# A change to a kernel

A Trainium2 kernel in raw Bass. Each change is traced through the code before it is run; then its result is given, and at the end why.

## The inputs

The reference program's inputs, by name, type and shape:

~~~text
x: float32 [128, 32, 128]
ctx_1024: float32 [128, 257, 128]
mask_BxS2_bk0: bool [128, 257]
mask_Bx1x1xS2_if1: int32 [128, 1, 1, 257]
L0_xattn_g1: float32 [128]
L0_xattn_b1: float32 [128]
L0_xattn_g2: float32 [128]
L0_xattn_b2: float32 [128]
L0_xattn_Wq: float32 [128, 1024]
L0_xattn_Wkv: float32 [128, 2048]
L0_xattn_Wout: float32 [1024, 128]
L0_attn_W_in: float32 [128, 128]
L0_attn_b_in: float32 [128]
L0_attn_W_gate: float32 [128, 128]
L0_attn_b_gate: float32 [128]
L0_attn_forget_lambda: float32 [128]
L0_ffn_w_gate: float32 [384, 128]
L0_ffn_w_up: float32 [384, 128]
L0_ffn_w_down: float32 [128, 384]
L1_xattn_W_q: float32 [128, 128]
L1_xattn_b_q: float32 [128]
L1_xattn_W_k: float32 [128, 128]
L1_xattn_b_k: float32 [128]
L1_xattn_W_v: float32 [128, 128]
L1_xattn_b_v: float32 [128]
L1_xattn_W_o: float32 [128, 128]
L1_xattn_b_o: float32 [128]
L1_attn_W_qkv: float32 [128, 384]
L1_attn_b_qkv: float32 [384]
L1_attn_W_proj: float32 [128, 128]
L1_attn_b_proj: float32 [128]
L1_ffn_gate_w: float32 [16, 128]
L1_ffn_w_gate_up: float32 [16, 128, 128]
L1_ffn_w_down: float32 [16, 64, 128]
L1_ffn_shared_w_gate: float32 [352, 128]
L1_ffn_shared_w_up: float32 [352, 128]
L1_ffn_shared_w_down: float32 [128, 352]
L1_ffn_shared_gate_w: float32 [1, 128]
~~~

## The kernel

This version passes the check below. Parts that the changes do not touch are left out, as marked.

~~~python
from contextlib import ExitStack
import numpy as np
import concourse.bass as bass
from concourse import mybir
F32 = mybir.dt.float32
BF16 = mybir.dt.bfloat16
F32R = mybir.dt.float32r
U8 = mybir.dt.uint8
I32 = mybir.dt.int32
ALU = mybir.AluOpType
ACT = mybir.ActivationFunctionType
AX = mybir.AxisListType
ABSMAX = bass.bass_isa.ReduceOp.absmax
ds = bass.ds
P = 128
B, L, D = 128, 32, 128
N_CTX = 257
# ... lines 18 to 21 left out
CHUNKS = TOK // CH
# ... lines 23 to 140 left out
def setup(k, io):
    nc = k.nc
    keep = k.keep
    sb = lambda name, shape, dt=F32: keep.enter_context(nc.sbuf_tensor(name, shape, dt))
# ... lines 145 to 175 left out
    with ExitStack() as stack:
# ... lines 177 to 195 left out
        stats_ready = k.sem("x_stats_ready")
# ... lines 197 to 368 left out
def xattn0_inputs(k, io, stack):
# ... lines 370 to 372 left out
    with ExitStack() as st:
# ... lines 374 to 384 left out
        with nc.Block() as block:
# ... lines 386 to 429 left out
            def _(act):
                act.sem_inc(copied, 2)
                with act.Fori(0, CHUNKS // 2) as g:
                    c = g * 2
                    for u in range(2):
                        act.wait_ge(turned, c + (u + 3))
                        nc.scalar.activation(k.latT[:, ds((c + u) * CH, CH)], bank[u][:], ACT.Identity, bias=k.b2c,
                                             scale=k.g2c).then_inc(copied, 1)
# ... lines 438 to 450 left out
def xattn0(k, io):
    nc = k.nc
    with ExitStack() as stack:
        xattn0_inputs(k, io, stack)
        sb = lambda name, shape, dt=F32: stack.enter_context(nc.sbuf_tensor(name, shape, dt))
        psum = lambda name: stack.enter_context(nc.psum_tensor(name, [P, CH], F32))
        sem = k.sem
# ... lines 458 to 465 left out
        bias = sb("a_bias", [P, 8, KEYS0])
# ... lines 467 to 489 left out
        x_stats_ready = sem("a_x_stats_ready")
# ... lines 491 to 498 left out
        with nc.Block() as block:
# ... lines 500 to 531 left out
            def _(pool):
# ... lines 533 to 536 left out
                nc.gpsimd.memset(bias[:, :, 2 * P:2 * P + L], 0.0).then_inc(zeroed, 1)
                spread = lambda a: a[:].unsqueeze(1).broadcast_to([P, 2, D])
                def step(g, j):
# ... lines 540 to 552 left out
                    if b == 3 and live(g, j, 8):
# ... lines 554 to 564 left out
                        nc.gpsimd.tensor_scalar(bias[:, slots, 0:2 * P], kept[:, u, :, 0:2 * P], NEG0, -NEG0, ALU.mult, ALU.add)
                        nc.gpsimd.tensor_scalar(bias[:, slots, KEYS0 - 1:KEYS0], kept[:, u, :, 2 * P:N_CTX], NEG0, -NEG0,
# ... lines 567 to 569 left out
            def _(dve):
                def mask(g, j, grp):
# ... lines 572 to 575 left out
                    nc.vector.tensor_tensor_reduce(
                        out=neg[:, grp, :], in0=score_ps[grp % 2][:, 0:KEYS0], in1=bias[:, n, :], scale=-DH0 ** -0.5,
                        scalar=3.4e38, op0=ALU.add, op1=ALU.min, accum_out=nmax[:, par, grp:grp + 1]).then_inc(masked, 1)
                def step(g, j):
# ... lines 580 to 632 left out
                    if b == 0 and live(g, j, -1):
                        wait_apart(k, dve, x_added, t)
                        tile_stats(k, t - 1).then_inc(x_stats_ready, 1)
                dve.wait_ge(zeroed, 1)
                run_steps(dve, step, LEAD, LAG)
                dve.wait_ge(x_stats_ready, TILES)
            @block.scalar
            def _(act):
                def exp(g, j, grp):
                    s, par = g * 8 + j, (j + 1) % 2
                    act.wait_ge(masked, s * 4 + (5 + grp))
                    nc.scalar.activation(prob[:, par, grp, :], neg[:, grp, :], ACT.Exp, bias=nmax[:, par, grp:grp + 1],
                                         scale=-1.0, accum_out=rsum[:, par, grp:grp + 1]).then_inc(exped, 1)
                def normalise(g, j, grp):
                    part = prob[:, (j + 1) % 2, grp, 0:2 * P]
                    return nc.scalar.activation(part, part, ACT.Copy, scale=rinv[:, (j + 1) % 2, grp:grp + 1])
# ... lines 649 to 703 left out
                        wait(pe, probT_ready[2], s)
                    for grp in range(GROUPS):
                        last = nc.tensor.transpose(turn_ps[kt][:, grp * P:(grp + 1) * P],
                                                   prob[:, j % 2, grp, kt * P:(kt + 1) * P], k.ident[:])
                    last.then_inc(turned[kt], 1)
                def turn_tails(g, j):
                    pe.wait_ge(tail_prob_ready, g * 8 + j + 1)
                    wait_apart(k, pe, probT_ready[0], g * 8 + j + 1)
                    for i in range(2):
                        last = nc.tensor.transpose(turn_ps[0][:, i * P:(i + 1) * P], prob_tail[:, j % 2, i].rearrange("p f n -> p (f n)"), k.ident[:])
                    last.then_inc(turned[2], 1)
                def values(g, j, kt):
                    s = g * 8 + j
                    pe.wait_ge(probT_ready[kt], s + 1)
                    if kt == 0:
                        wait(pe, oT_ready, s)
                    for half in range(2):
                        nc.tensor.matmul(out_ps[:, half, 0:2 * P], xn[:, j, kt, :], probT[:, kt, half * 2 * P:(half + 1) * 2 * P],
                                         start=(kt == 0), stop=False)
                def tail_values(g, j):
                    s = g * 8 + j
                    pe.wait_ge(probT_ready[2], s + 1)
                    if j % 4 == 0:
                        pe.wait_ge(tail_loaded[j // 4], (g + 1) * 64)
                    for half in range(2):
                        rows = slice(half * HALF, (half + 1) * HALF)
                        last = nc.tensor.matmul(out_ps[:, half, 0:2 * P], tail[rows, j, :], probT[rows, 2, 0:2 * P], start=False, stop=True)
                    last.then_inc(out_ready, 1)
                def query(g, j):
                    ahead, hg = quarter(j % 4)
                    t = tile_of(g, j)
                    wait(pe, q_copied, (t + ahead) * 4 + hg)
                    for h in range(4):
                        last = nc.tensor.matmul(q_ps[:, h * P:(h + 1) * P], k.A[:, 4 * hg + h, :],
                                                k.latT[:, ds((t + ahead) * P, P)], start=True, stop=True)
                    last.then_inc(q_ready, 1)
                def step(g, j):
                    s, t, u, b = g * 8 + j, tile_of(g, j), j // 4, j % 4
                    here, ahead = live(g, j, 0), live(g, j, 1)
                    if ahead:
                        score(g, j, 0)
                        score(g, j, 1)
                    if here:
                        turn(g, j, 0)
                        turn(g, j, 1)
                    if ahead:
                        score(g, j, 2)
                        score(g, j, 3)
                    if live(g, j, 4 * quarter(b)[0] - b):
                        query(g, j)
                    if b == 0 and live(g, j, -1):
                        pe.wait_ge(oT_ready, s)
                        wait(pe, xnT_ready, s + 3 if live(g, j, 2) else B)
                        for h in range(H):
                            last = nc.tensor.matmul(proj_ps, oT[:, h, :], k.U[:, h, :], start=(h == 0), stop=(h == H - 1))
                        last.then_inc(proj_ready, 1)
                    if here:
                        values(g, j, 0)
                        turn_tails(g, j)
                    if live(g, j, 3):
                        n = (j + 3) % 8
                        pe.wait_ge(xn_ready, s + 4)
                        wait(pe, xnT_ready, s + 3)
                        if b == 0:
                            wait(pe, x_added, t)
                        for kt in range(2):
                            last = nc.tensor.transpose(ctx_ps[:, kt * P:(kt + 1) * P], xn[:, n, kt, :], k.ident[:])
                        last.then_inc(ctx_turned, 1)
                    if here:
                        values(g, j, 1)
                        tail_values(g, j)
                run_steps(pe, step, LEAD, LAG)
    k.xattn0_weights.close()
def rglru0(k, io):
    nc = k.nc
    with ExitStack() as stack:
        sb = lambda name, shape: stack.enter_context(nc.sbuf_tensor(name, shape, F32))
        psum = lambda name: stack.enter_context(nc.psum_tensor(name, [P, CH], F32))
        sem = k.sem
        yT = sb("r_yT", [P, TOK])
# ... lines 784 to 789 stand in the diff
        gates_done, gates_read, chain = sem("r_gates_done"), sem("r_gates_read"), sem("r_softplus_chain")
        with nc.Block() as block:
            @block.tensor
            def _(pe):
                with pe.Fori(0, CHUNKS // 2) as g:
                    c = g * 2
                    for u in range(2):
                        pe.wait_ge(gates_read, c + (u + 1))
                        y = yT[:, ds((c + u) * CH, CH)]
                        nc.tensor.matmul(in_ps[u][:], k.w_in[:], y, start=True, stop=True)
                        nc.tensor.matmul(rec_ps[u][:], k.w_gate[:], y, start=True, stop=True).then_inc(gates_done, 1)
            @block.scalar
            def _(act):
                act.wait_ge(chain, 1)
                nc.scalar.activation(sp_[:, 1:2], sp_[:, 0:1], ACT.Exp, scale=-1.0).then_inc(chain, 1)
                act.sem_inc(gates_read, 2)
                def gates(c):
                    for u in range(2):
                        act.wait_ge(gates_done, c + (u + 1))
                        cols = ds((c + u) * CH, CH)
                        nc.scalar.activation(gate_in[:, cols], in_ps[u][:], ACT.Sigmoid, bias=k.b_in)
                        nc.scalar.activation(alpha[:, cols], rec_ps[u][:], ACT.Sigmoid, bias=k.b_gate).then_inc(gates_read, 1)
                gates(0)
                with act.Fori(1, CHUNKS // 2) as g:
                    gates(g * 2)
                act.wait_ge(gates_read, CHUNKS + 2)
                act.wait_ge(chain, 17)
                nc.scalar.activation(alpha[:], alpha[:], ACT.Exp, scale=sp_[:, 5:6]).then_inc(gates_read, 1)
                act.wait_ge(gates_read, CHUNKS + 3)
            @block.vector
            def _(dve):
                size, e, q, q2, t, rate = (sp_[:, j:j + 1] for j in range(6))
                nc.vector.scalar_tensor_tensor(size, k.lam, -1.0, k.lam, ALU.mult, ALU.max).then_inc(chain, 1)
                dve.wait_ge(chain, 2)
                nc.vector.tensor_scalar(q, e, 2.0, None, ALU.add).then_inc(chain, 1)
                dve.wait_ge(chain, 3)
                nc.vector.reciprocal(q, q).then_inc(chain, 1)
                dve.wait_ge(chain, 4)
                nc.vector.tensor_tensor(q, q, e, ALU.mult).then_inc(chain, 1)
                dve.wait_ge(chain, 5)
                nc.vector.tensor_tensor(q2, q, q, ALU.mult).then_inc(chain, 1)
                dve.wait_ge(chain, 6)
                nc.vector.tensor_scalar(t, q2, 1.0 / 17, None, ALU.mult).then_inc(chain, 1)
                for n, odd in enumerate((15, 13, 11, 9, 7, 5, 3)):
                    dve.wait_ge(chain, 7 + n)
                    nc.vector.scalar_tensor_tensor(t, t, 1.0 / odd, q2, ALU.add, ALU.mult).then_inc(chain, 1)
                dve.wait_ge(chain, 14)
                nc.vector.scalar_tensor_tensor(t, t, 1.0, q, ALU.add, ALU.mult).then_inc(chain, 1)
                nc.vector.tensor_scalar(q2, k.lam, 0.0, -8.0, ALU.max, ALU.mult).then_inc(chain, 1)
                dve.wait_ge(chain, 16)
                nc.vector.scalar_tensor_tensor(rate, t, -16.0, q2, ALU.mult, ALU.add).then_inc(chain, 1)
# ... lines 841 to 850 stand in the diff
                    for u in range(2):
                        a = alpha[:, ds((c + u) * CH, CH)]
                        pool.wait_ge(rooted, c + (u + 1))
                        nc.gpsimd.tensor_tensor(square[:, u], a, a, ALU.mult).then_inc(squared, 1)
                        pool.wait_ge(scanned, c + (u + 1))
                        nc.gpsimd.tensor_tensor(drive[:, u], gate_in[:, ds((c + u) * CH, CH)], yT[:, ds((c + u) * CH, CH)], ALU.mult)\
# ... lines 857 to 873 stand in the diff
                    nc.vector.tensor_copy(alpha[:, ds((c + u) * CH, CH)].rearrange("p (b l) -> p b l", l=L)[:, :, 0:1],
                                          k.zero[:].unsqueeze(1).broadcast_to([P, CH // L, 1])).then_inc(cleared, 1)
                    dve.wait_ge(rooted, c + (u + 3))
                    dve.wait_ge(drive_ready, c + (u + 1))
                    nc.vector.tensor_tensor(drive[:, u], drive[:, u], beta[:, u], ALU.mult).then_inc(half_driven, 1)
                    dve.wait_ge(half_driven, c + (u + 1))
                    dve.wait_ge(cleared, c + (u + 1))
                    dve.wait_ge(turned, c + (u + 1))
                    nc.vector.tensor_tensor_scan(h[:, u], alpha[:, cols], drive[:, u], 0.0, ALU.mult, ALU.add)\
                        .then_inc(scanned, 1)
                def add(g, u):
                    c = g * 2
                    dve.wait_ge(turned, c + (u + 3))
                    xc = k.x[:, ds((c + u) * CH, CH)]
# ... lines 888 to 910 stand in the diff
                pe.sem_inc(turned, 2)
                with pe.Fori(0, CHUNKS // 2) as g:
                    c = g * 2
                    for u in range(2):
                        pe.wait_ge(scanned, c + (u + 3))
                        pe.wait_ge(added, c + 1)
                        for j in range(4):
                            last = nc.tensor.transpose(hT_ps[u][:, j * P:(j + 1) * P], h[:, u, j * P:(j + 1) * P], k.ident[:])
                        last.then_inc(turned, 1)
def tensor_scale(k, name, stack, maxima, factor=None):
    nc = k.nc
    n = maxima.shape[1]
    q = stack.enter_context(nc.sbuf_tensor(f"{name}_scale", [P, 4, n], F32))
    chain, reduced = k.sem(f"{name}_chain"), k.sem(f"{name}_reduced")
    with nc.Block() as block:
        @block.vector
        def _(dve):
            nc.vector.tensor_reduce(q[:, 0], maxima, AX.X, ALU.max, apply_absolute_value=True).then_inc(chain, 1)
            dve.wait_ge(reduced, 1)
            scaled = 1
            if factor is not None:
                nc.vector.tensor_scalar(q[:, 1], q[:, 1], factor, None, ALU.mult).then_inc(chain, 1)
                scaled = 2
                dve.wait_ge(chain, scaled)
            nc.vector.tensor_scalar(q[:, 2], q[:, 1], 1.0 / QMAX, 1e-12, ALU.mult, ALU.max).then_inc(chain, 1)
            dve.wait_ge(chain, scaled + 1)
            nc.vector.reciprocal(q[:, 3], q[:, 2]).then_inc(chain, 1)
            dve.wait_ge(chain, scaled + 2)
            if factor is not None:
                nc.vector.tensor_scalar(q[:, 3], q[:, 3], factor, None, ALU.mult).then_inc(chain, 1)
                dve.wait_ge(chain, scaled + 3)
        @block.gpsimd
        def _(pool):
            pool.wait_ge(chain, 1)
            nc.gpsimd.partition_all_reduce(q[:, 1], q[:, 0], P, ABSMAX).then_inc(reduced, 1)
            pool.wait_ge(reduced, 1)
    return [(q[:, 2, t:t + 1], q[:, 3, t:t + 1]) for t in range(n)]
def ffn0(k, io):
    nc = k.nc
    with ExitStack() as stack:
        sb = lambda name, shape: stack.enter_context(nc.sbuf_tensor(name, shape, F32))
        sem = k.sem
        yT = sb("f_yT", [P, TOK])
        layer_norm_T(k, "f_ln", yT)
        up, gate = sb("f_up", [P, FB0, TOK]), sb("f_gate", [P, FB0, TOK])
        maxima = sb("f_max", [P, 2, CHUNKS, FB0])
        W = 2 * CH
        ITEMS = FB0 * TOK // W
        part = sb("f_part", [P, 3, W])
        gs_max, o_max = sb("f_gs_max", [P, 1, ITEMS]), sb("f_o_max", [P, 1, ITEMS])
        [(step, inv)] = tensor_scale(k, "f_y", stack, yT[:].unsqueeze(1))
        with ExitStack() as st:
            halves = lambda name, n: st.enter_context(nc.sbuf_tensor(f"f_{name}", [P, 2, n], F32R))
            y, w_up, w_gate = halves("y", TOK), halves("w_up", FF0), halves("w_gate", FF0)
            weights = ((w_up, k.f_up), (w_gate, k.f_gate))
            up_ps, gate_ps = ([st.enter_context(nc.psum_tensor(f"f_{n}{j}", [P, CH], F32)) for j in range(FB0)] for n in ("up", "gate"))
            scaled, y_ready, y_hi, y_lo, w_hi, w_lo = (sem(f"f_{n}") for n in ("y_scaled", "y_ready", "y_hi", "y_lo", "w_hi", "w_lo"))
            done = {"up": sem("f_up_done"), "gate": sem("f_gate_done")}
            copied = {"up": sem("f_up_copied"), "gate": sem("f_gate_copied")}
            maxed = {"up": sem("f_up_maxed"), "gate": sem("f_gate_maxed")}
            sides = (("up", up, up_ps, w_up), ("gate", gate, gate_ps, w_gate))
            with nc.Block() as block:
                @block.scalar
                def _(act):
                    def scale(c):
                        cols = ds(c * CH, CH)
                        nc.scalar.activation(yT[:, cols], yT[:, cols], ACT.Identity, bias=k.rne[:], scale=inv).then_inc(scaled, 1)
                    scale(0)
                    for w, whole in weights:
                        nc.scalar.activation(w[:, HI], whole[:], ACT.Copy).then_inc(w_hi, 1)
                    scale(1)
                    act.sem_inc(copied["gate"], FB0)
                    act.sem_inc(copied["up"], FB0)
                    def upper_half(c):
                        wait_apart(k, act, y_ready, c + 1)
                        nc.scalar.activation(y[:, HI, ds(c * CH, CH)], yT[:, ds(c * CH, CH)], ACT.Copy).then_inc(y_hi, 1)
                    def chunk(c, more):
                        if more:
                            upper_half(c + 1)
                        for n, t, ps, w in sides:
# ... lines 991 to 994 left out
                    with act.Fori(2, CHUNKS) as c:
                        scale(c)
# ... lines 997 to 1002 left out
                def _(dve):
# ... lines 1004 to 1007 left out
                    def chunk(c, more):
                        if more:
# ... lines 1010 to 1050 left out
        with nc.Block() as block:
            @block.scalar
            def _(act):
                def step(n, u):
                    static = isinstance(n, int)
                    if not static or n + 2 < ITEMS:
                        nc.scalar.activation(item(all_gate, n + 2), item(all_gate, n + 2), ACT.Identity, bias=k.rne[:], scale=gate_inv)\
                            .then_inc(g_scaled, 1)
                    if not static or n >= 0:
# ... lines 1060 to 1062 left out
                        nc.scalar.activation(part[:, u, :], item(all_gate, n), ACT.Sigmoid, scale=gate_step).then_inc(sig_ready, 1)
# ... lines 1064 to 1105 left out
        with nc.Block() as block:
            @block.scalar
            def _(act):
                with act.Fori(0, ITEMS // 2) as g:
                    for u in range(2):
                        n = g * 2 + u
                        nc.scalar.activation(item(all_up, n), item(all_up, n), ACT.Identity, bias=k.rne[:], scale=up_inv).then_inc(up_scaled, 1)
                        nc.scalar.activation(item(all_gate, n), item(all_gate, n), ACT.Identity, bias=k.rne[:], scale=gs_inv)\
# ... lines 1114 to 1145 left out
        x_stats_ready, o_scaled, o_quantised, down_done, down_copied, turned, added = (
            sem(f"f_{n}") for n in ("x_stats_ready", "o_scaled", "o_quantised", "down_done", "down_copied", "turned", "added"))
        with nc.Block() as block:
            @block.scalar
            def _(act):
                def scale_o(c):
                    o = up[:, :, ds(c * CH, CH)]
                    nc.scalar.activation(o, o, ACT.Identity, bias=k.rne[:], scale=o_inv).then_inc(o_scaled, 1)
                def two_chunks(c, more):
                    for u in range(2):
                        if more:
                            scale_o(c + (2 + u))
                        act.wait_ge(down_done, c + (u + 1))
                        act.wait_ge(turned, c + (u + 1))
                        nc.scalar.activation(part[:, u, 0:CH], down_ps[u][:], ACT.Copy).then_inc(down_copied, 1)
# ... lines 1161 to 1164 left out
                with act.Fori(0, CHUNKS // 2 - 1) as g:
                    two_chunks(g * 2, True)
                two_chunks(CHUNKS - 2, False)
            @block.vector
            def _(dve):
# ... lines 1170 to 1173 left out
                def two_chunks(c, more):
                    for u in range(2):
                        if more:
                            quantise(c + (2 + u))
                        dve.wait_ge(turned, c + (u + 3))
                        xc = k.x[:, ds((c + u) * CH, CH)]
                        nc.vector.tensor_tensor(xc, turn_ps[u][:], xc, ALU.add).then_inc(added, 1)
                    wait_apart(k, dve, added, c + 3)
                    for j in range(8):
                        last = tile_stats(k, c * 4 + j)
                    last.then_inc(x_stats_ready, 1)
# ... lines 1185 to 1187 left out
                with dve.Fori(0, CHUNKS // 2 - 1) as g:
                    two_chunks(g * 2, True)
                two_chunks(CHUNKS - 2, False)
                dve.wait_ge(x_stats_ready, CHUNKS // 2)
# ... lines 1192 to 1210 left out
def xattn1(k, io):
    nc = k.nc
    sem = k.sem
    with ExitStack() as stack:
        sb = lambda name, shape, dt=F32: stack.enter_context(nc.sbuf_tensor(name, shape, dt))
        q_all = sb("b_q", [P, TOK])
        tailT = sb("b_tailT", [P, B])
        with ExitStack() as st:
# ... lines 1219 to 1226 left out
            with nc.Block() as block:
# ... lines 1228 to 1249 left out
                def _(act):
                    act.sem_inc(copied, 2)
                    with act.Fori(0, CHUNKS // 2) as g:
                        c = g * 2
                        for u in range(2):
                            act.wait_ge(projected, c + (u + 1))
                            nc.scalar.activation(q_all[:, ds((c + u) * CH, CH)], q_ps[u][:], ACT.Identity, bias=k.bq1).then_inc(copied, 1)
# ... lines 1257 to 1267 left out
        bias = sb("b_bias", [P, 8, N_CTX])
# ... lines 1269 to 1295 left out
        x_stats_ready, biased = sem("b_x_stats_ready"), sem("b_biased")
# ... lines 1297 to 1301 left out
        with nc.Block() as block:
# ... lines 1303 to 1330 left out
            def _(pool):
                def step(g, j):
# ... lines 1333 to 1355 left out
                    if b == 3 and live(g, j, 8):
# ... lines 1357 to 1362 left out
                        nc.gpsimd.tensor_scalar(bias[:, slots, :], kept[:, u], NEG1, -NEG1, ALU.mult, ALU.add).then_inc(keys_ready, 1)
                run_steps(pool, step, LEAD)
            @block.vector
            def _(dve):
                def mask(g, j, grp):
# ... lines 1368 to 1372 left out
                    nc.vector.tensor_tensor_reduce(
                        out=neg[:, par, grp, :], in0=score_ps[grp][:, 0:N_CTX], in1=bias[:, n, :], scale=-DH1 ** -0.5,
                        scalar=3.4e38, op0=ALU.add, op1=ALU.min, accum_out=nmax[:, par, grp:grp + 1]).then_inc(masked, 1)
                def step(g, j):
# ... lines 1377 to 1401 left out
                    if b == 1 and live(g, j, -4):
# ... lines 1403 to 1407 left out
                        tile_stats(k, t - 1).then_inc(x_stats_ready, 1)
# ... lines 1409 to 1413 left out
                dve.wait_ge(x_stats_ready, TILES)
            @block.scalar
            def _(act):
                def exp(g, j, grp):
                    s, n, par = g * 8 + j, (j + 2) % 4, j % 2
                    act.wait_ge(masked, s * 4 + (9 + grp))
                    nc.scalar.activation(prob[:, n, grp, :], neg[:, par, grp, :], ACT.Exp, bias=nmax[:, par, grp:grp + 1],
                                         scale=-1.0, accum_out=rsum[:, n, grp:grp + 1]).then_inc(exped, 1)
                def step(g, j):
# ... lines 1423 to 1438 left out
                    if b == 0 and live(g, j, -1):
                        act.wait_ge(sum_ready, t)
                        wait(act, proj_ready, t - 1)
                        nc.scalar.activation(oT[:], oT_sum[:], ACT.Identity, bias=k.bv1).then_inc(oT_ready, 1)
# ... lines 1443 to 1535 left out
def attn1(k, io):
    nc = k.nc
    sem = k.sem
    POOL_HEADS = 12
    with ExitStack() as stack:
        sb = lambda name, shape, dt=F32: stack.enter_context(nc.sbuf_tensor(name, shape, dt))
# ... lines 1542 to 1560 left out
        x_stats_ready = sem("s_x_stats_ready")
        LEAD, LAG = 5, 2
        row_wide = lambda a, n: a.unsqueeze(2).broadcast_to([P, H, n])
        with nc.Block() as block:
# ... lines 1565 to 1583 left out
            def _(dve):
                def step(g, u):
# ... lines 1586 to 1607 left out
                    if live_tile(g, u, -2):
                        wait_apart(k, dve, x_added, t - 1)
                        tile_stats(k, t - 2).then_inc(x_stats_ready, 1)
# ... lines 1611 to 1627 left out
                dve.wait_ge(x_stats_ready, TILES)
            @block.scalar
            def _(act):
                def step(g, u):
# ... lines 1632 to 1636 left out
                    if live_tile(g, u, 2):
# ... lines 1638 to 1640 left out
                        for h in range(POOL_HEADS, H):
                            last = nc.scalar.activation(spread[:, n, :, h, :], keys[:, n].rearrange("p (b l) -> p b l", l=L), ACT.Copy,
                                                        scale=k.head_of_feature[:, h:h + 1])
# ... lines 1644 to 1647 left out
                    if live_tile(g, u, 1):
# ... lines 1649 to 1651 left out
                        nc.scalar.activation(expd[:, n], shifted[:, n], ACT.Exp, scale=DH1 ** -0.5).then_inc(exped, 1)
                    if live_tile(g, u, 3):
# ... lines 1654 to 1657 left out
                        nc.scalar.activation(q[:, n], qk_ps[:, 0:P], ACT.Identity, bias=k.bq2).then_inc(q_ready, 1)
                        nc.scalar.activation(keys[:, n], qk_ps[:, P:2 * P], ACT.Identity, bias=k.bk2).then_inc(keys_ready, 1)
                    if live_tile(g, u, -1):
                        act.wait_ge(out_turned, t)
                        nc.scalar.activation(oT[:], proj_ps[:, 0:P], ACT.Identity, bias=k.bv2).then_inc(oT_ready, 1)
# ... lines 1663 to 1725 left out
def moe_routing(k, yT, y, combT, share, sh_row, weights, loads):
    nc = k.nc
    sem = k.sem
    GRP = CH // P
    with ExitStack() as stack:
        sb = lambda name, shape, dt=F32: stack.enter_context(nc.sbuf_tensor(name, shape, dt))
# ... lines 1732 to 1800 left out
        with nc.Block() as block:
            @block.vector
            def _(dve):
                def mark(n, x, top, top_rank, one):
# ... lines 1805 to 1812 left out
                    nc.vector.tensor_tensor(one[:], marked[:], wide(top_rank[:]), ALU.is_equal).then_inc(chain, 1)
# ... lines 1814 to 1900 left out
    sem = k.sem
# ... lines 1902 to 1904 left out
        sb = lambda name, shape: stack.enter_context(nc.sbuf_tensor(name, shape, F32))
# ... lines 1906 to 2082 left out
    def sem(name):
        k.in_use.append(nc.alloc_semaphore(name=name))
        return k.in_use[-1]
    k.sem = sem
# ... lines 2087 to 2152 left out
~~~

## The check

Each version is built for the chip and then run in the instruction-level simulator with its race detector on. The run must end, and the outputs must be finite and agree with the reference within bounds. A version can fail by a data race, a semaphore race, a deadlock, NaN or inf, wrong values, a read of memory that it has not written, or a refusal by the build. The simulator fills memory that was never written with NaN and refuses most reads of bytes that still belong to an earlier tile.

## Change 1, to the kernel above

~~~diff
--- before.py
+++ after.py
@@ -784,6 +784,7 @@
         layer_norm_T(k, "r_ln", yT)
         gate_in, alpha = sb("r_gate_in", [P, TOK]), sb("r_alpha", [P, TOK])
         sp_ = sb("r_softplus", [P, 6])
+        one = sb("r_one", [P, 1])
         beta, square, drive, h = (sb(f"r_{n}", [P, 2, CH]) for n in ("beta", "square", "drive", "h"))
         in_ps, rec_ps = [psum("r_in0"), psum("r_in1")], [psum("r_rec0"), psum("r_rec1")]
         hT_ps = [psum("r_hT0"), psum("r_hT1")]
@@ -841,10 +842,11 @@
                 dve.wait_ge(chain, 17)
         squared, rooted, beta_ready, drive_ready, cleared, scanned, turned, added = (
             sem(f"r_{n}") for n in ("squared", "rooted", "beta_ready", "drive_ready", "cleared", "scanned", "turned", "added"))
-        half_driven, x_stats_ready = sem("r_half_driven"), sem("r_x_stats_ready")
+        half_driven, x_stats_ready, one_ready = sem("r_half_driven"), sem("r_x_stats_ready"), sem("r_one_ready")
         with nc.Block() as block:
             @block.gpsimd
             def _(pool):
+                nc.gpsimd.memset(one[:], 1.0).then_inc(one_ready, 1)
                 pool.sem_inc(rooted, 2)
                 with pool.Fori(0, CHUNKS // 2) as g:
                     c = g * 2
@@ -857,17 +859,17 @@
                             .then_inc(drive_ready, 1)
             @block.scalar
             def _(act):
+                act.wait_ge(one_ready, 1)
                 with act.Fori(0, CHUNKS // 2) as g:
                     c = g * 2
                     for u in range(2):
+                        act.wait_ge(squared, c + (u + 1))
+                        act.wait_ge(scanned, c + (u + 1))
+                        nc.scalar.activation(beta[:, u], square[:, u], ACT.Identity, bias=one[:], scale=-1.0).then_inc(beta_ready, 1)
                         act.wait_ge(beta_ready, c + (u + 1))
                         nc.scalar.activation(beta[:, u], beta[:, u], ACT.Sqrt, bias=k.tiny[:]).then_inc(rooted, 1)
             @block.vector
             def _(dve):
-                def start(g, u):
-                    c = g * 2
-                    dve.wait_ge(squared, c + (u + 1))
-                    nc.vector.tensor_scalar(beta[:, u], square[:, u], -1.0, 1.0, ALU.mult, ALU.add).then_inc(beta_ready, 1)
                 def finish(g, u):
                     c = g * 2
                     cols = ds((c + u) * CH, CH)
@@ -888,23 +890,17 @@
                     nc.vector.tensor_tensor(xc, hT_ps[u][:], xc, ALU.add).then_inc(added, 1)
                 dve.sem_inc(added, 1)
                 dve.sem_inc(scanned, 2)
-                def two_chunks(g, more):
+                def two_chunks(g):
                     finish(g, 0)
                     finish(g, 1)
-                    if more:
-                        start(g + 1, 0)
-                        start(g + 1, 1)
                     add(g, 0)
                     add(g, 1)
                     wait_apart(k, dve, added, g * 2 + 3)
                     for j in range(8):
                         last = tile_stats(k, g * 8 + j)
                     last.then_inc(x_stats_ready, 1)
-                start(0, 0)
-                start(0, 1)
-                with dve.Fori(0, CHUNKS // 2 - 1) as g:
-                    two_chunks(g, True)
-                two_chunks(CHUNKS // 2 - 1, False)
+                with dve.Fori(0, CHUNKS // 2) as g:
+                    two_chunks(g)
                 dve.wait_ge(x_stats_ready, CHUNKS // 2)
             @block.tensor
             def _(pe):
~~~

### Trace

1. The diff, hunk by hunk.
- Hunk 1 adds `one = sb("r_one", [P, 1])`, an fp32 SBUF column.
- Hunk 2 adds semaphore `one_ready` and a Pool `memset(one[:], 1.0)` ahead of the Pool loop.
- Hunk 3, ACT: adds `act.wait_ge(one_ready, 1)`. In each turn it adds waits on `squared` and `scanned`, and an Identity activation from `square[:, u]` to `beta[:, u]` that increments `beta_ready`.
- Hunk 3, DVE: deletes `start`, which held `dve.wait_ge(squared, c + (u + 1))` and the `tensor_scalar` into `beta`.
- Hunk 4 deletes the four `start` calls, two before the loop and two inside it, and drops the peeled last trip, so `two_chunks(g)` runs for all `CHUNKS // 2` trips.

2. Operand legality and first writer of `one`. The Trainium skill's ScalarE page gives ACTIVATE as `func(scale * in + bias)`, where the bias may be a per-partition [128,1] pointer and the scale an immediate. `bias=one[:], scale=-1.0` therefore computes 1 - square, the same value as the removed `tensor_scalar(..., -1.0, 1.0, ALU.mult, ALU.add)`. Source and destination are SBUF. `one` is written by the Pool memset, which increments `one_ready` on completion, and ACT waits for 1 before its first activation. Nothing else touches `one`. The growth is 4 bytes a partition before any padding, so no space sum is formed. This closes.

3. Does the new ACT producer read `square` only when it is written, and does Pool overwrite it only after the read? Let n = c + u. Pool waits `rooted >= n + 1`; `pool.sem_inc(rooted, 2)` gives the initial 2. For n = 0 and n = 1 it goes at once. For n = 2 it needs 3, so sqrt 0 has completed. Sqrt 0 comes after ACT's wait on `beta_ready >= 1`, which the Identity of chunk 0 supplies after reading `square[:, 0]`. A middle chunk n = 4 needs 5, so sqrt 2 is done, the previous user of slot 0. In the other direction ACT waits `squared >= n + 1`, and the n+1st square is the increment that meets it. Closed by `act.wait_ge(squared, c + (u + 1))`.

4. Does the Identity overwrite `beta[:, u]` too early? The last reader of slot u is the DVE multiply `drive[:, u] * beta[:, u]` of chunk n-2. `dve.sem_inc(scanned, 2)` sets the base. For n = 2 ACT needs `scanned >= 3`, so scan 0 has completed. Scan 0 is issued after `dve.wait_ge(half_driven, 1)`, so the multiply that read beta has completed. For n = 5 the need is 6, so four scans (0 to 3) are done, and chunk 3 was the previous user of slot 1. For n = CHUNKS - 1 the need is CHUNKS, which is 2 plus scans 0 to CHUNKS - 3. The ACT wait on `scanned` closes this. The in-place Sqrt then waits for `beta_ready >= n + 1`, which now counts only ACT's Identities, so the same-engine read after write is covered as well.

5. Is there a cycle? Scan n needs `rooted >= n + 3`, hence sqrt n. Sqrt n needs square n and scan n-2. Square n needs sqrt n-2. Drive n needs `scanned >= n + 1`, hence scan n-2. PE's turn n needs `scanned >= n + 3` and `added >= c + 1`. With base 1, `added` needs c adds, which are those of earlier trips. Every dependency goes backwards in n or within one chunk in order, so no deadlock appears. The `turned` and `added` counts keep their constants, and `wait_apart(k, dve, added, g * 2 + 3)` still matches 1 + 2(g + 1). The last trip, formerly peeled, differs only in having no `start`, so one uniform loop does the same work.

6. What else did the deleted wait guard? `start` carried the only printed DVE wait on `squared`. In the old order, `start(0, 0)` and `start(0, 1)` ran before the loop, and inside trip g the next pair was started before `finish(g + 1, ...)`. So whenever DVE reached `finish` for chunk n, it had already waited for `squared >= n + 1`.

7. Who depends on that? `finish` sets `c` and `cols` and then at once issues `nc.vector.tensor_copy(alpha[:, ds((c + u) * CH, CH)].rearrange("p (b l) -> p b l", l=L)[:, :, 0:1], k.zero...)`, which writes the first position of every sequence of chunk n's `alpha` with zero. Pool's `nc.gpsimd.tensor_tensor(square[:, u], a, a, ALU.mult)`, with `a = alpha[:, ds((c + u) * CH, CH)]`, reads exactly those bytes. In the old version the square had completed, by `squared >= n + 1`, before the zero was written.

8. Is there another order in the new code? First trip, n = 0: DVE performs two `sem_inc`s, enters the Fori and issues the copy with no wait before it. `dve.wait_ge(rooted, c + (u + 3))`, which would imply the square is done, stands after the copy, as do `drive_ready`, `half_driven`, `cleared` and `turned`. Pool meanwhile does the `one` memset, adds 2 to `rooted`, and issues square 0. Nothing on Pool waits for DVE before square 0, since its wait on `scanned` follows the square. So the write of alpha by DVE and the read by Pool are unordered.

9. Do later chunks escape? For n = 1, DVE has passed `rooted >= 3`, so sqrt 0, and hence square 0, is done, but not square 1. For n = 2, the waits in `finish(0, 1)` and `add(0, ...)` imply sqrt 1 and turns 0 and 1. Square 2 needs only sqrt 0, and nothing orders it before DVE's third copy. The same gap recurs at the last chunk. Engines run independently and synchronise only through semaphores, as the Trainium skill's architecture page says, so no hidden order helps.

10. Consequence for values. Where the copy wins, `a` is 0 at the first position of each sequence, beta becomes 1 there instead of sqrt(1 - alpha²), and the drive is wrong. Whether the values go wrong depends on timing; the lack of order does not.

11. Remaining places. The scan reads alpha after `cleared`, on DVE itself. `gate_in` and `yT` are only read here. `one_ready` has a single increment and a single wait. `beta_ready` lost its DVE increment together with `start`, so only one engine increments it. No semaphore race shows.

12. Weighing. The new ACT path is consistently ordered. The fault is the unprotected write-after-read on `alpha` between DVE's clearing copy and Pool's square, present from chunk 0 on every schedule. Wrong values would be its possible effect, ranked below it. The forecast is a data race reported at the first chunk.

Verdict before the run: it fails with a data race (chance of passing: 3 in 100).

### Result

The version failed with a data race.

~~~text
RaceCondition: Single-core race (core 0)
WRITE(r_alpha) without proper synchronization with prior op READ(r_alpha) which is Pool instruction #743, but this WRITE is only synchronized with Pool instructions through #741.
Prior Instruction I-5173 :  PL TensorTensor out=[dt.float32@r_square_set:[[1024, 128], [1, 512]]] in=[dt.float32@r_alpha_set:R[Pool_tmp_5178][[4096, 128], [1, 512]], dt.float32@r_alpha_set:R[Pool_tmp_5178][[4096, 128], [1, 512]]] op=AluOpType.mult  update:S[r_squared]++1
Current Instruction I-5239 : DVE TensorCopy out=[dt.float32@r_alpha_set:R[DVE_tmp_5246][[4096, 128], [32, 16]]] in=[dt.float32@zero_set:[[1, 128], [0, 16], [1, 1]]]  update:S[r_cleared]++1
~~~

## Trying a fix

Steps 6 to 8 of the trace found this fault. The message's DVE TensorCopy writing `r_alpha` is the clearing copy in `finish`; its prior read, Pool instruction #743, is the `square` multiply, and DVE is synchronized only through #741. The wait on `squared`, deleted with `start`, must return before the copy.

~~~diff
--- before.py
+++ after.py
@@ -874,4 +874,5 @@
                     c = g * 2
                     cols = ds((c + u) * CH, CH)
+                    dve.wait_ge(squared, c + (u + 1))
                     nc.vector.tensor_copy(alpha[:, ds((c + u) * CH, CH)].rearrange("p (b l) -> p b l", l=L)[:, :, 0:1],
                                           k.zero[:].unsqueeze(1).broadcast_to([P, CH // L, 1])).then_inc(cleared, 1)
~~~

`squared` is raised only by Pool's squares, so count c + u + 1 proves that chunk's read of `alpha` has completed before the copy. Square n needs sqrt n-2 and drive n-1, which reach back only to earlier scans, so the wait adds no cycle. The deleted `start` used the same count, so a semaphore race is unlikely. No memory is added. The remaining risk is a second race hidden by this one, most likely in the uniform loop or left-out helpers. Chance of passing: 93 in 100.

The patched version passed the check.

The run confirms that the restored wait closes the reported race and that no second fault shows in the check; it was not run on a chip. The patch cures the fault: each clearing copy now follows its chunk's square. It keeps the ACT producer and the uniform loop, and gives up only the unordered overlap of copy and square. By the printed lines, moving the copy below `dve.wait_ge(rooted, c + (u + 3))` should order it too, since sqrt n follows ACT's wait for square n; that form was not run.

## Why change 1 failed

Before the change, `start` waited for `squared` ahead of `finish` for the same chunk, and so also ordered the clearing of `alpha` after Pool's read. The rule comes from the code and from the Trainium skill's architecture page: engines run in parallel and synchronise only through semaphores. A chip is exposed too: a zero that lands first makes beta 1 at sequence starts. How often timing would produce that was not run.

The trace in hindsight. Steps 6 to 8 decided the case and hold, and step 9 rightly carries the gap to later chunks: `rooted >= 3` covers square 0 and leaves square 1 open.

The patched version keeps the new ACT producer, its waits and the uniform loop, so steps 2 to 5 hold up in the simulator as well. No decisive step rested on left-out lines; the body of `wait_apart` is unseen, and the finding does not need it.

To carry over. When a producer moves to another engine and its wait is deleted, list every later access on the old engine, read or write, that the wait also ordered, and check that another wait still orders it. Here that access was the in-place clearing of `alpha` against Pool's read.
